# A change to a kernel

A Trainium2 kernel in raw Bass. Each change is traced through the code before it is run; then its result is given, and at the end why.

## The inputs

From the reference program:

~~~python
kernel_name = 'mk_gnn_preln_d4_gnn_r32_1e4fd7'
~~~

The reference program's inputs, by name, type and shape:

~~~text
x: float32 [3125, 256]
src: int32 [50000]
dst: int32 [50000]
edge_attr_64: float32 [50000, 64]
edge_weight: float32 [50000]
L1_gnn_Wq: float32 [256, 256]
L1_gnn_bq: float32 [256]
L1_gnn_Wk: float32 [256, 256]
L1_gnn_bk: float32 [256]
L1_gnn_Wv: float32 [256, 256]
L1_gnn_bv: float32 [256]
L1_gnn_We: float32 [256, 64]
L1_gnn_Wskip: float32 [256, 256]
L1_gnn_bskip: float32 [256]
L2_gnn_W0: float32 [256, 256]
L2_gnn_att_src0: float32 [1, 8, 32]
L2_gnn_att_dst0: float32 [1, 8, 32]
L2_gnn_b0: float32 [256]
L2_gnn_W1: float32 [64, 256]
L2_gnn_att_src1: float32 [1, 1, 64]
L2_gnn_att_dst1: float32 [1, 1, 64]
L2_gnn_b1: float32 [64]
L3_gnn_W: float32 [256, 256]
L3_gnn_W_e: float32 [64, 256]
L3_gnn_att_src: float32 [8, 32]
L3_gnn_att_dst: float32 [8, 32]
L3_gnn_att_edge: float32 [8, 32]
L3_gnn_bias: float32 [256]
L3_gnn_gamma: float32 [256]
L3_gnn_beta: float32 [256]
~~~

## The kernel

This version passes the check below. Parts that the changes do not touch are left out, as marked.

~~~python
from contextlib import ExitStack, contextmanager
import math
import numpy as np
import concourse.bass as bass
from concourse import mybir
F32 = mybir.dt.float32
I32 = mybir.dt.int32
BF16 = mybir.dt.bfloat16
ALU = mybir.AluOpType
ACT = mybir.ActivationFunctionType
AX = mybir.AxisListType
P = 125
N = 3125
ROWS = 128
NT = N // P
E = 50000
ET = E // P
D = 256
ED = 64
H = 8
C = D // H
# ... lines 22 to 34 left out
class Tally:
    def __init__(self, eng, sem, base=0):
        self.eng, self.sem, self.base, self.n = eng, sem, base, 0
    def up(self, ins):
        ins.then_inc(self.sem, 1)
        self.n += 1
    def then(self, ins):
        self.up(ins)
        self.eng.wait_ge(self.sem, self.base + self.n)
# ... lines 44 to 50 left out
        ph.sem = take
# ... lines 52 to 54 left out
def peeled(eng, count, body):
    body(0)
    with eng.Fori(1, count) as i:
        body(i)
# ... lines 59 to 68 left out
def constants_phase(nc, con):
    with phase(nc) as ph:
# ... lines 71 to 73 left out
        dv = ph.sem("c_dve")
        with nc.Block() as block:
            @block.gpsimd
            def _(pool):
                pool.iota(ii[:], [[1, 256]], base=0, channel_multiplier=0).then_inc(made, 1)
                pool.iota(pi[:], [[1, 1]], base=0, channel_multiplier=1).then_inc(made, 1)
# ... lines 80 to 89 left out
                c.then(dve.tensor_scalar(con["after"][:], con["iota"][:, 0:128], con["part"][:, 0:1], None, ALU.is_gt))
def rotation_list_phase(nc, con, w_e, src_e, dst_e, fields, prefixes, ends):
    with phase(nc) as ph:
        sb = lambda n, s, d=F32: ph.enter_context(nc.sbuf_tensor(n, s, d))
        sem = lambda n: ph.sem(n)
        ident, after, ones = con["ident"], con["after"], con["ones"]
# ... lines 96 to 107 left out
        (loaded, padset, filled, dv, angles, waves, versions, offsets, counted, spread, tabled, lined, listed) = (
            sem(f"l0_{n}") for n in ("loaded", "padset", "filled", "dve", "angles", "waves", "versions", "offsets",
                                     "counted", "spread", "tabled", "lined", "listed"))
        with nc.Block() as block:
            @block.sync
            def _(sp):
                sp.dma_start(srci[:], src_e).then_inc(loaded, 16)
                sp.dma_start(dsti[:], dst_e).then_inc(loaded, 16)
                sp.dma_start(w[:], w_e).then_inc(loaded, 16)
# ... lines 117 to 121 left out
                sp.dma_start(fields.rearrange("(p n) f -> p (n f)", p=P), pay[:].rearrange("p n f -> p (n f)")).then_inc(con["fields_kept"], 16)
# ... lines 123 to 129 left out
            def _(pe):
# ... lines 131 to 133 left out
                pe.matmul(ps_b[:, 0:ET], ones[0:1, 0:128], cum[:], start=True, stop=True).then_inc(spread, 1)
# ... lines 135 to 144 left out
            def _(dve):
                c = Tally(dve, dv)
                dve.wait_ge(loaded, 48)
# ... lines 148 to 160 left out
                dve.tensor_tensor(off[:], cum[:], col[:], ALU.subtract).then_inc(offsets, 1)
                c.then(dve.tensor_scalar(ti[:], w[:], 1 / (2 * math.pi), None, ALU.mult))
                c.then(dve.tensor_copy(ta[:], ti[:]))
                dve.wait_ge(spread, 1)
# ... lines 165 to 204 left out
                dve.tensor_tensor(pay[:, 0:ET, BETA], tc[:], tb[:], ALU.subtract).then_inc(listed, 1)
# ... lines 206 to 209 left out
def rotation_phase(nc, con, fields_of, prefixes, ends, MT, later_loads):
    with phase(nc) as ph:
        sb = lambda n, s, d=F32: ph.enter_context(nc.sbuf_tensor(n, s, d))
        sem = lambda n: ph.sem(n)
        ident, after, iota, iota1, part = (con[k] for k in ("ident", "after", "iota", "iota1", "part"))
        U = range(UB)
# ... lines 216 to 245 left out
        dv = sem("r_dve")
# ... lines 247 to 250 left out
        loaded = [sem(f"r_loaded{p}") for p in range(2)]
# ... lines 252 to 258 left out
        def count(eng):
            return eng.value_load(con["rounds"][0:1, 0:1], min_val=1, max_val=LIST_BLOCKS // (2 * UB) - 2)
        def following(i, p):
            return (i, 1) if p == 0 else (i + 1, 0)
        def started(i, p):
            return p == 1 or not opening(i)
# ... lines 265 to 270 stand in the diff
            def _(pool):
                STEPS_OF = 3
                def seek(m, q):
                    pool_wait(pool, sought, (m + 1) * UB)
                    pool.tensor_scalar(coli[:, q, :], sums[:, 0, :], 0.5, ET / 2, ALU.mult, ALU.add).then_inc(pl, 1)
                    pool.tensor_scalar(entry[:, 0, :], entry[:, 0, :], float(UB * FILL), None, ALU.add).then_inc(moved, 1)
# ... lines 277 to 280 left out
                def fetch(m, q):
# ... lines 282 to 284 left out
                    if not (isinstance(m, int) and m < 2):
# ... lines 286 to 289 left out
                    for u in U:
                        pool.indirect_dma_start(out=got[:, q, u, :], out_offset=None, in_=fields_of,
                                                in_offset=bass.IndirectOffsetOnAxis(ap=at[:, q, u:u + 1], axis=0)).then_inc(loaded[q], 32 // UB)
                def body(i):
                    for p in range(2):
                        m = 2 * i + p
                        fetch(m + 2, p)
                        seek(m + 3, 1 - p)
                seek(0, 0)
                pool.wait_ge(con["fields_kept"], 16)
# ... lines 300 to 304 left out
                peeled(pool, more + 1, body)
                for q in range(2):
                    pool_wait(pool, loaded[q], more * 32 + 64)
# ... lines 308 to 310 left out
            def _(dve):
                STEPS_OF = 26
                start = 1
                def fields(c, i, p):
                    dve.wait_ge(loaded[p], i * 32 + 32)
                    c.then(dve.tensor_tensor(second[:], entry[:, 2, :], got[:, p, :, PLACE], ALU.subtract))
                    c.up(dve.tensor_scalar(entry[:, 2, :], entry[:, 2, :], float(UB * FILL), None, ALU.add))
                    c.up(dve.tensor_scalar(first_w[:], second[:], 1.0, side[:, 0:1], ALU.subtract, ALU.mult))
# ... lines 319 to 323 left out
                    dve.wait_ge(dv, c.base + c.n)
# ... lines 325 to 328 left out
                def references(c, i, p, u):
                    if u == 0:
                        dve.wait_ge(writes, 2 * i + p + 1)
                        dve.wait_ge(rows, 2 * i + p + 1)
                        dve.wait_ge(dv, c.base + c.n)
# ... lines 334 to 339 left out
                def nearest(c, p):
                    dve.wait_ge(dv, c.base + c.n)
# ... lines 342 to 353 left out
                def gather(c, p):
                    dve.wait_ge(dv, c.base + c.n)
# ... lines 356 to 361 left out
                def close(c, p):
                    dve.wait_ge(dv, c.base + c.n)
                    dve.tensor_tensor(lower[:, p], lt[:, :, 0, :], lt[:, :, 1, :], ALU.add).then_inc(built, 1)
# ... lines 365 to 450 left out
            def _(act):
# ... lines 452 to 454 left out
                def lasts(m, q, u):
                    if u == 0:
                        act.wait_ge(judged, m + 1)
                    act.activation(apart[:, u, :], iota1[:], ACT.Abs, bias=fld[:, q, u, WR:WR + 1], scale=-1.0).then_inc(spaced, 1)
                    act.wait_ge(spaced, m * UB + u + 1)
                    act.activation(last[:, q, u, :], apart[:, u, :], ACT.Relu, bias=final[:, q, 0, u:u + 1], scale=final[:, q, 1, u:u + 1]).then_inc(lasted, 1)
# ... lines 461 to 463 left out
                def seek(m):
                    if not (isinstance(m, int) and m == 0):
                        act.wait_ge(moved, m)
                    for u in U:
                        act.activation(upto[:, u, :], ends[:], ACT.Sign, bias=entry[:, 0, u:u + 1], scale=-1.0, accum_out=sums[:, 0, u:u + 1]).then_inc(sought, 1)
                def fetch(m, i, q):
# ... lines 470 to 472 left out
                    for u in U:
                        act.activation(beneath[:, u, :], prefix[:, q, u, :], ACT.Sign, bias=entry[:, 1, u:u + 1], scale=-1.0, accum_out=sums[:, 1, u:u + 1]).then_inc(placed, 1)
                def body(i):
                    for p in range(2):
                        n = 2 * i + p
                        act.wait_ge(uset, n + 1)
                        for u in U:
                            act.copy(upper[:, u, :], ps_w[p][:, 256 + u * 128:384 + u * 128]).then_inc(evac[u], 1)
                        if started(i, p):
                            for u in U:
                                changes(n - 1, u)
                        for k in range(LEVELS - 1):
                            for u in U:
                                act.wait_ge(level[u], n * (LEVELS - 1) + k + 1)
                                if k < LEVELS - 2:
                                    act.copy(powers[:, k, u].rearrange("p a c -> p (a c)"), ps_n[u][:, 0:256]).then_inc(evac[u], 1)
                                else:
                                    act.copy(powers[:, k, u, 1, 0:64], ps_n[u][:, 128:192]).then_inc(evac[u], 1)
                            if started(i, p) and k in VERSIONS_AFTER:
                                changed(n - 1, VERSIONS_AFTER.index(k))
                            if k == 1:
                                fetch(n + 2, i + 1, p)
                            if k in (2, 4):
                                lasts(n, p, k // 2 - 1)
                            if k == 3:
                                seek(n + 3)
# ... lines 499 to 604 left out
STEPS = USED
assert STEPS % (4 * CH) == 0
SQ = STEPS // 4
# ... lines 608 to 610 left out
G = 4
# ... lines 612 to 615 left out
FIELD_AT = [0]
# ... lines 617 to 620 left out
RUN = 16
CHUNKS = STEPS // RUN
assert RUN * H == 128 and RUN == STAIRS * PAIR
HW = C + 1
MW = H * HW
RW = MW + H
LANE = RUN + 1
def graph_work(nc, ph, con, g, src2, dst2, dst_e, live, targets, a, w):
    sb = lambda n, s, d=F32: ph.enter_context(nc.sbuf_tensor(n, s, d))
    sem = lambda n: ph.sem(n)
    ident, ones, part = con["ident"], con["ones"], con["part"]
    B = NT - 1
# ... lines 633 to 648 left out
    folded, dv, iot, loaded, compared, counted, kset, gathered, turned = (
# ... lines 650 to 652 left out
    class work:
        @staticmethod
        def sync(sp):
# ... lines 656 to 666 left out
            spread = bass.AP(targets.tensor, targets.offset, [[P, SQ], [SQ * P, 4], [1, P]])
# ... lines 668 to 719 left out
        def stairs(dve, c):
            tg = trow[:].rearrange("a (r j) -> a r j", j=PAIR * STAIRS)[:, :, ::PAIR]
            c.then(dve.tensor_tensor(away[:], tg, tg[:, :, 0:1].to_broadcast([1, WORDS, STAIRS]), ALU.subtract))
            for j in range(STAIRS - 1, 0, -1):
                below = away[:, :, j - 1] if j > 1 else tg[:, :, 0]
                scale = float(1 << (FIELD_AT[j] - (FIELD_AT[j - 1] if j > 1 else 0)))
# ... lines 726 to 757 left out
        def close(dve, c):
            dve.wait_ge(nextset, 16)
            dve.tensor_tensor(lvn[:], lvn[:], lv[:], ALU.not_equal).then_inc(ended, 1)
# ... lines 761 to 769 left out
def dense_phase(nc, con, layer, X, acc, ntab, weight, width, bias, tables, base=None, settle=False, loads=(), graph=None, borders=None):
    U = 5
    GROUPS = NT // U
    with phase(nc) as ph:
        sb = lambda n, s, d=F32: ph.enter_context(nc.sbuf_tensor(f"d{layer}_{n}", s, d))
        sem = lambda n: ph.sem(f"d{layer}_{n}")
        ident = con["ident"]
        st = sb("st", [P, NT, 6])
        mean, dif, var, rstd, nb = (sb(n, [P, NT]) for n in ("mean", "dif", "var", "rstd", "nb"))
# ... lines 779 to 787 left out
        dv, spread, rooted, ready, hset, tset, tcopied, mmdone, evac = (
            sem(n) for n in ("dve", "spread", "rooted", "ready", "hset", "tset", "tcopied", "mmdone", "evac"))
        stored = [sem(f"stored{u}") for u in range(U)]
# ... lines 791 to 808 left out
        with nc.Block() as block:
# ... lines 810 to 941 left out
            def _(act):
# ... lines 943 to 951 left out
                def body(i):
                    act.wait_ge(ready, i + 1)
                    for u in range(U):
                        n = i * U + u
                        act.activation(normal(n, u), X[:, bass.ds(n, 1), :].rearrange("p a d -> p (a d)"), ACT.Relu,
                                       bias=nb[:, bass.ds(n, 1)], scale=rstd[:, bass.ds(n, 1)]).then_inc(hset, 1)
                    copied(i, 0)
                    copied(i, 1)
                    if not last(i):
                        root(i + 1)
                    for u in range(2, U):
                        copied(i, u)
                    if layer:
                        clear(i)
# ... lines 966 to 991 left out
                def body(i):
                    for u in range(U):
                        turn(i, u)
                        if u:
                            multiply(i, u - 1)
                    multiply(i, U - 1)
                    if work and i == 3:
                        work.turn(pe)
# ... lines 1000 to 1002 left out
            if stores:
                @block.sync
                def _(sp):
# ... lines 1006 to 1014 left out
                    def body(i):
                        for u in range(U):
                            n = i * U + u
                            if layer == 1:
                                sp.wait_ge(lined, n + 1)
                                sp.dma_start(tables[0][bass.ds(n * P, P), 0:D], stage[:, u, D:2 * D]).then_inc(stored[u], 16)
                                sp.dma_start(tables[0][bass.ds(n * P, P), D:D + MW], moved[:, u, :]).then_inc(stored[u], 16)
                            else:
                                sp.wait_ge(evac, n + 1)
                                sp.dma_start(tables[0][bass.ds(n * P, P), :], stage[:, u, :]).then_inc(stored[u], 16)
# ... lines 1025 to 1032 left out
                    for u in range(U):
                        sp.wait_ge(stored[u], 16 * stores * GROUPS)
                    if loads:
                        sp.wait_ge(brought, 16 * len(loads))
def load_stairs(eng, g, at):
    return eng.value_load(g["stairs"][0:1, bass.ds(at, 1)], min_val=0, max_val=(1 << 24) - 1)
# ... lines 1039 to 1044 left out
def load_attributes(nc, sp, i, b, word, attr, attr_t, done):
    first = (i * STAIRS - (word & 31)) * (PAIR * P)
    for v in range(GP):
# ... lines 1048 to 1050 left out
        sp.dma_start(attr[v], attr_t[:, bass.ds(edge, PAIR * P)]).then_inc(done, 16)
def load_borders(sp, borders, lane, flag, c, h, done):
    sp.dma_start(lane[:, h], borders[0][:, bass.ds(c, 1), :].rearrange("(o a) c x -> o a (c x)", o=1)).then_inc(done[h], 16)
    sp.dma_start(flag[:, h].rearrange("q a e -> q (a e)"), borders[1][:, bass.ds(c, 1), :].rearrange("q c x -> q (c x)")).then_inc(done[h], 16)
def blend_phase(nc, con, g, acc, queries, table, targets, attr_t, we, we3, edge_parts, borders):
    B = RUN // G
    LEAD = B + B // 2
    SCALE = 1.0 / math.sqrt(C)
    WIDE = D + MW
    with phase(nc) as ph:
        sb = lambda n, s, d=F32: ph.enter_context(nc.sbuf_tensor(f"b_{n}", s, d))
        sem = lambda n: ph.sem(f"b_{n}")
# ... lines 1063 to 1078 left out
        on, back = sb("on", [1, H, LANE]), sb("back", [1, H, LANE])
# ... lines 1080 to 1098 left out
        distant, mset, summed, added, dv, rescaled = (sem(n) for n in ("distant", "mset", "summed", "added", "dve", "rescaled"))
# ... lines 1100 to 1102 left out
        loaded, laned, kept = ([sem(f"{n}{k}") for k in range(2)] for n in ("loaded", "laned", "kept"))
# ... lines 1104 to 1114 left out
        def known(c, n):
            return isinstance(c, int) and c < n
        def ends_at(c, n):
            return isinstance(c, int) and c >= n
# ... lines 1119 to 1121 left out
        with nc.Block() as block:
# ... lines 1123 to 1126 left out
                def body(c, h):
                    pool_wait(pool, staged, c + 1)
                    for b in range(B):
                        if not known(c, 2):
                            pool_wait(pool, summed, (c - 2) * B + b + 1)
                        if b == B - 1 and not ends_at(c, CHUNKS - 1):
                            if not known(c, 1):
                                for k in range(B):
                                    pool.wait_ge(gathered[(1 - h) * B + k], (c - 1 - (1 - h)) * 8 * G + 16 * G)
                                pool.nop(nofuse=True)
                            stage(c + 1, 1 - h)
                        for u in range(G):
                            s = b * G + u
                            pool.indirect_dma_start(out=rows[:, h, s, :], out_offset=None, in_=table,
                                                    in_offset=bass.IndirectOffsetOnAxis(ap=istage[:, h, s:s + 1], axis=0)).then_inc(gathered[h * B + b], 16)
# ... lines 1142 to 1144 left out
            def _(sp):
# ... lines 1146 to 1149 left out
                def body(c, h):
                    if not known(c, 2):
                        keep(c - 2, h)
                        sp.wait_ge(broad, (c - 1) * B)
                        sp.wait_ge(peaked, c - 1)
                        sp.nop(nofuse=True)
                    sp.dma_start(places[:, h], targets[:, bass.ds(c * (RUN * P), RUN * P)].to_broadcast([P, RUN * P])).then_inc(loaded[h], 16)
                    load_borders(sp, borders, lane, flag, c, h, laned)
                    word = load_stairs(sp, g, c)
                    for b in range(B):
                        if not known(c, 1):
                            sp.wait_ge(parted, c * B + b - B + 1)
                            sp.nop(nofuse=True)
                        load_attributes(nc, sp, c, b, word, [attr[v * ED:(v + 1) * ED, b] for v in range(GP)], attr_t, attrset[b])
# ... lines 1164 to 1166 left out
                for h in range(2):
                    sp.wait_ge(kept[h], 16 * (CHUNKS // 2))
            @block.scalar
            def _(act):
                def turn(c, h, b):
                    n = c * B + b
                    k = b % 2
                    if b == 0:
                        act.wait_ge(loaded[h], (c - h) * 8 + 16)
# ... lines 1176 to 1178 left out
                    act.activation(x, places[:, h, b * G * P:(b + 1) * G * P], ACT.Abs, bias=minus[0:P, :]).then_inc(broad, 1)
                    act.wait_ge(broad, n + 1)
                    act.activation(x, x, ACT.Relu, scale=-1.0, bias=con["ones"][0:P, 0:1]).then_inc(hot_ts, 1)
                def spot(c, h, b):
# ... lines 1183 to 1185 left out
                    for u in range(G):
                        act.activation(hot[:, h, b * G + u, :], con["iota"][0:P, 0:P], ACT.Abs, scale=-1.0,
                                       bias=g["dstl"][:, bass.ds(n * G + u, 1)]).then_inc(distant, 1)
                    act.wait_ge(distant, (n + 1) * G)
                    x = hot[:, h, b * G:(b + 1) * G]
                    act.activation(x, x, ACT.Relu, scale=-1.0, bias=con["ones"][0:P, 0:1]).then_inc(hotset, 1)
# ... lines 1192 to 1197 left out
                def body(c, h):
                    chain = not ends_at(c, CHUNKS - 1)
                    for b in range(B):
                        here, ahead, hence = (block_at(c, h, b + k) for k in (LEAD, LEAD + 1, 1))
                        if here:
                            ask(*here, 0)
                        if b == 0 and not known(c, 0):
                            act.wait_ge(gapped, c + 1)
                            act.activation(weight[:], gap[:], ACT.Exp, scale=SCALE).then_inc(weighed, 1)
                        if ahead:
                            turn(*ahead)
                        if here:
                            ask(*here, 1)
                        if b == B - 1 and chain:
                            act.wait_ge(fading, c + 2)
                            act.activation(fade[:, 1], fade[:, 0], ACT.Exp, scale=SCALE).then_inc(faded, 1)
                        if hence:
                            spot(*hence)
# ... lines 1216 to 1223 left out
            def _(pe):
                def ask(c, h, b, v, word):
                    n = c * B + b
                    t = node_tiles(nc, word, b)[v]
# ... lines 1228 to 1251 left out
                def part(c, h, b):
# ... lines 1253 to 1255 left out
                    for w in range(PAIR):
                        at = MW + w * GP * H
                        mm = pe.matmul(ps_o[0:P, at:at + GP * H], attr[:, b, w * P:(w + 1) * P], split[:].rearrange("q v h -> q (v h)"), start=True, stop=True)
                    mm.then_inc(parted, 1)
                def total(c, h, b):
                    n = c * B + b
                    pe.wait_ge(hotset, n + 1)
                    pe.wait_ge(mset, n + 1)
                    for u in range(G):
                        at = u // PAIR * 512
# ... lines 1266 to 1277 stand in the diff
                        if b == B - 2 and chain:
                            pe.wait_ge(scored, (c + 2) * B)
                            pe.transpose(peak_t, score[:, 1 - h].rearrange("p s h -> p (s h)"), ident[0:P, 0:P]).then_inc(turned, 1)
                        if here:
                            ask(*here, 1, word)
                            keys(*here, 1)
# ... lines 1284 to 1303 left out
                word = load_stairs(pe, g, 0)
                for b in range(LEAD - B):
                    ask(0, 0, b, 0, word)
                    keys(0, 0, b, 0)
                    ask(0, 0, b, 1, word)
# ... lines 1309 to 1312 left out
            def _(dve):
                STEPS_OF = 8
                BEGUN = 5
                def offer(c, h, b):
# ... lines 1317 to 1322 left out
                    v = mine[:, :, D:].rearrange("p u (h c) -> p u h c", h=H)[:, :, :, 0:C]
                    dve.tensor_tensor(v, v, k.rearrange("p (u h c) -> p u h c", u=G, h=H), ALU.add).then_inc(used, 1)
                def judge(c, h, b):
# ... lines 1326 to 1328 left out
                    dve.tensor_reduce(score[:, h, b * G:(b + 1) * G, :], products, AX.X, ALU.add).then_inc(scored, 1)
# ... lines 1330 to 1341 left out
                def add(c, h, b, word, v):
# ... lines 1343 to 1351 left out
                    dve.tensor_tensor(row, row, ps_o[0:P, v * 512:v * 512 + MW], ALU.add).then_inc(added, 1)
                def body(c, h):
# ... lines 1354 to 1359 left out
                    for b in range(B):
# ... lines 1361 to 1392 left out
                        if b == B - 1 and chain:
                            dve.wait_ge(returned, e + 1)
                            dve.tensor_tensor(gap[:], score[:, 1 - h], most_e.rearrange("p (s h) -> p s h", h=H), ALU.subtract).then_inc(gapped, 1)
                        if here:
                            judge(*here)
                        if b == B - 2 and chain:
# ... lines 1399 to 1407 left out
                            dve.wait_ge(dv, k.base + k.n)
# ... lines 1409 to 1431 left out
                word = load_stairs(dve, g, CHUNKS - 1)
                for v in range(GP):
                    add(CHUNKS - 1, (CHUNKS - 1) % 2, B - 1, word, v)
def attend_phase(nc, con, g, layer, acc, ntab, table, targets, borders, edge_parts=None, asides=()):
    own = layer == 2
    nw = 2 * H if own else H
    mw = RW if own else MW
    B = RUN // G
    RING = 3
    LEAD = 2 * B
    assert CHUNKS % RING == 1
    with phase(nc) as ph:
        sb = lambda n, s, d=F32: ph.enter_context(nc.sbuf_tensor(f"t{layer}_{n}", s, d))
        sem = lambda n: ph.sem(f"t{layer}_{n}")
# ... lines 1446 to 1460 left out
        on, back = sb("on", [1, H, LANE]), sb("back", [1, H, LANE])
# ... lines 1462 to 1482 left out
        mset, summed, added, dv, rescaled, begun, holding = (sem(n) for n in ("mset", "summed", "added", "dve", "rescaled", "begun", "holding"))
        aside = sem("aside")
        gathered = [sem(f"gathered{k}") for k in range(RING * B)]
        loaded, laned, partset = ([sem(f"{n}{k}") for k in range(RING)] for n in ("loaded", "laned", "partset"))
# ... lines 1487 to 1498 left out
        def known(c, n):
            return isinstance(c, int) and c < n
        def ends_at(c, n):
            return isinstance(c, int) and c >= n
# ... lines 1503 to 1507 left out
        with nc.Block() as block:
# ... lines 1509 to 1516 left out
                def body(c, r, i):
                    pool_wait(pool, staged, c + 1)
                    for b in range(B):
                        if not known(c, RING):
                            pool_wait(pool, summed, (c - RING) * B + b + 1)
                        if b == B - 1 and not ends_at(c, CHUNKS - 1):
                            stage(*later(c, r, i, 1))
                        for u in range(G):
                            s = b * G + u
                            pool.indirect_dma_start(out=rows[:, r, s, :], out_offset=None, in_=table,
                                                    in_offset=bass.IndirectOffsetOnAxis(ap=istage[:, r, s:s + 1], axis=0)).then_inc(gathered[r * B + b], 16)
# ... lines 1528 to 1530 left out
            def _(sp):
                def body(c, r, i):
                    if not known(c, RING):
                        sp.wait_ge(broad, (c - RING + 1) * B)
                        sp.nop(nofuse=True)
                    sp.dma_start(places[:, r], targets[:, bass.ds(c * (RUN * P), RUN * P)].to_broadcast([P, RUN * P])).then_inc(loaded[r], 16)
                    if not known(c, RING):
                        sp.wait_ge(peaked, c - RING + 1)
                        sp.nop(nofuse=True)
                    load_borders(sp, borders, lane, flag, c, r, laned)
                    if edge_parts is not None:
                        sp.dma_start(parts[:, r].rearrange("p s h -> p (s h)"), edge_parts[bass.ds(c, 1)].rearrange("a p x -> (a p) x")).then_inc(partset[r], 16)
                rounds(sp, body)
            @block.scalar
            def _(act):
                def turn(c, r, i, b):
                    n = c * B + b
                    if b == 0:
                        act.wait_ge(loaded[r], i * 16 + 16)
# ... lines 1550 to 1552 left out
                    act.activation(x, places[:, r, b * G * P:(b + 1) * G * P], ACT.Abs, bias=minus[0:P, :]).then_inc(broad, 1)
                    act.wait_ge(broad, n + 1)
                    act.activation(x, x, ACT.Relu, scale=-1.0, bias=con["ones"][0:P, 0:1]).then_inc(hot_ts, 1)
                def spot(c, r, i, b):
# ... lines 1557 to 1559 left out
                    for u in range(G):
                        act.activation(hot[:, r, b * G + u, :], con["iota"][0:P, 0:P], ACT.Abs, scale=-1.0,
                                       bias=g["dstl"][:, bass.ds(n * G + u, 1)]).then_inc(distant, 1)
                    act.wait_ge(distant, (n + 1) * G)
                    x = hot[:, r, b * G:(b + 1) * G]
                    act.activation(x, x, ACT.Relu, scale=-1.0, bias=con["ones"][0:P, 0:1]).then_inc(hotset, 1)
                def body(c, r, i):
                    chain = not known(c, -1) and not ends_at(c, CHUNKS - 1)
                    for b in range(B):
                        ahead, hence = (block_at(c, r, i, b + k) for k in (LEAD + 1, 2))
                        if b == 2 and chain:
                            act.wait_ge(fading, c + 2)
                            act.activation(fade[:, 1], fade[:, 0], ACT.Exp).then_inc(faded, 1)
                        if ahead:
                            turn(*ahead)
                        if b == 3 and chain:
                            act.wait_ge(gapped, c + 2)
                            act.activation(weight, gap[:, 0], ACT.Exp).then_inc(weighed, 1)
                            if own:
                                act.activation(loopw[:], gap[:, 1], ACT.Exp).then_inc(weighed, 1)
                        if hence:
                            spot(*hence)
# ... lines 1582 to 1585 left out
            def _(pe):
# ... lines 1587 to 1609 left out
                def body(c, r, i):
                    chain = not known(c, -1) and not ends_at(c, CHUNKS - 1)
                    fresh = not ends_at(c, CHUNKS - 2)
                    word = load_stairs(pe, g, c + 2) if fresh else None
                    for b in range(B):
                        if chain and b == 0:
                            pe.wait_ge(scored, c + 2)
                            pe.transpose(peak_t, peak[:].rearrange("p s h -> p (s h)"), ident[0:P, 0:P]).then_inc(turned, 1)
                        if chain and b == 1:
                            pe.wait_ge(scanned, c + 2)
                            pe.transpose(ends_row[:, 0:128], head[:, P - 1:P], ident[:])
                            pe.transpose(ends_row[:, 128:256], tail[:, 0:1], ident[:]).then_inc(rowed, 1)
                        if chain and b == 2:
                            pe.wait_ge(begun, c + 2)
                            pe.matmul(starts[:, 0:1], begins[:, 0].rearrange("a s h -> a (s h)"), unit[:], start=True, stop=True)
                            pe.matmul(starts[:, 1:2], begins[:, 1].rearrange("a s h -> a (s h)"), unit[:], start=True, stop=True).then_inc(colled, 1)
                        if chain and b == 3:
                            pe.wait_ge(hotset, (c + 1) * B + 1)
                            pe.wait_ge(peaked, c + 2)
                            pe.matmul(factor, hot[0:1, (r + 1) % RING, 0, :], fade[:, 2], start=True, stop=True)
                            pe.transpose(most_e, most[:], ident[:]).then_inc(returned, 1)
                        if fresh:
                            expand(*later(c, r, i, 2), b, word)
                        if not known(c, 0):
                            total(c, r, i, b)
# ... lines 1635 to 1637 left out
            def _(dve):
# ... lines 1639 to 1673 left out
                def body(c, r, i):
# ... lines 1675 to 1681 left out
                    for b in range(B):
                        last = block_at(c, r, i, b - 1)
                        if not known(c, 0):
                            if b == 0:
                                dve.wait_ge(weighed, (c + 1) * (2 if own else 1))
# ... lines 1687 to 1694 left out
                        if chain and b == 3:
# ... lines 1696 to 1699 left out
                            dve.tensor_tensor(gap[:, 0], score[:], steps, ALU.subtract).then_inc(gapped, 1)
# ... lines 1701 to 1715 left out
                        if chain and b == 1:
# ... lines 1717 to 1725 left out
                            dve.wait_ge(dv, k.base + k.n)
# ... lines 1727 to 1729 left out
                            k.then(dve.tensor_tensor(fade[:, 0], on[:, :, 0], fade[:, 0], ALU.subtract))
# ... lines 1731 to 1739 left out
                    if not ends_at(c, CHUNKS - 2):
                        assert rate(*later(c, r, i, 2)) == (3 if own else 2)
# ... lines 1742 to 1745 left out
                s = Tally(dve, dv)
# ... lines 1747 to 1751 left out
                if asides:
                    dve.wait_ge(aside, len(asides) * NT)
                word = load_stairs(dve, g, CHUNKS - 1)
                add(CHUNKS - 1, 0, CHUNKS // RING, B - 1, word)
def attention_end_phase(nc, con, X, acc, table):
    U = 5
# ... lines 1758 to 1764 stand in the diff
        with nc.Block() as block:
            @block.sync
            def _(sp):
# ... lines 1768 to 1776 stand in the diff
            def _(act):
                def body(i):
                    for u in range(U):
                        act.wait_ge(low, i * U + u + 1)
                        act.activation(neg[:, u, :], neg[:, u, :], ACT.Exp).then_inc(powered, 1)
                peeled(act, NT // U, body)
            @block.vector
            def _(dve):
                c = Tally(dve, dv)
                c.then(dve.tensor_tensor(inv[:], acc[:, :, 0:MW].rearrange("p n (h c) -> p n h c", h=H)[:, :, :, C], acc[:, :, MW:RW], ALU.add))
                c.then(dve.tensor_scalar(alone[:], inv[:], 0.5, None, ALU.is_lt))
                c.up(dve.tensor_tensor(ws[:], acc[:, :, MW:RW], alone[:], ALU.add))
                c.then(dve.scalar_tensor_tensor(inv[:], inv[:], 1e-16, alone[:], ALU.add, ALU.add))
                c.then(dve.reciprocal(inv[:], inv[:]))
                c.then(dve.tensor_tensor(ws[:], ws[:], inv[:], ALU.mult))
                start = c.n
                PER = 3 * U
                def body(i):
                    c = Tally(dve, dv, i * PER + start)
# ... lines 1796 to 1802 stand in the diff
                                               acc[:, bass.ds(n, 1), 0:MW].rearrange("p a (h c) -> p (a h) c", h=H)[:, :, 0:C],
                                               inv[:, bass.ds(n, 1), :].rearrange("p a h -> p (a h)").unsqueeze(2).to_broadcast([P, H, C]), ALU.mult))
                        dve.wait_ge(loaded[u], 16 * i + 16)
                        c.up(dve.tensor_tensor(m.rearrange("p (h c) -> p h c", h=H), m.rearrange("p (h c) -> p h c", h=H),
# ... lines 1807 to 1813 stand in the diff
                    for u in range(U):
                        z = zs[:, u, :]
                        dve.wait_ge(powered, i * U + u + 1)
                        dve.scalar_tensor_tensor(z, z, 0.0, neg[:, u, :], ALU.max, ALU.add).then_inc(elu[u], 1)
                    for u in range(U):
                        n = i * U + u
                        x = X[:, bass.ds(n, 1), :].rearrange("p a d -> p (a d)")
                        dve.wait_ge(elu[u], i + 1)
                        dve.scalar_tensor_tensor(x, zs[:, u, :], -1.0, x, ALU.add, ALU.add).then_inc(done, 1)
                peeled(dve, NT // U, body)
def final_phase(nc, con, X, acc, base, gamma, out):
    U = 5
    with phase(nc) as ph:
# ... lines 1827 to 1837 stand in the diff
                t = Tally(dve, scaled)
                t.then(dve.tensor_scalar(inv[:], acc[:, :, 0:MW].rearrange("p n (h c) -> p n h c", h=H)[:, :, :, C], 1e-16, None, ALU.add))
                t.then(dve.reciprocal(inv[:], inv[:]))
                m = lambda n: acc[:, bass.ds(n, 1), 0:MW].rearrange("p a (h c) -> p (a h) c", h=H)[:, :, 0:C]
                z = lambda n: base[:, bass.ds(n, 1), :].rearrange("p a d -> p (a d)")
                def gauge(i):
                    for u in range(U):
                        n = i * U + u
                        dve.tensor_tensor(m(n), m(n), inv[:, bass.ds(n, 1), :].rearrange("p a h -> p (a h)").unsqueeze(2).to_broadcast([P, H, C]), ALU.mult).then_inc(scaled, 1)
                    for u in range(U):
                        n = i * U + u
                        dve.wait_ge(scaled, i * (2 * U) + u + 3)
                        dve.tensor_tensor(z(n).rearrange("p (h c) -> p h c", h=H), z(n).rearrange("p (h c) -> p h c", h=H), m(n), ALU.add).then_inc(scaled, 1)
                    for u in range(U):
                        n = i * U + u
                        dve.wait_ge(scaled, i * (2 * U) + U + u + 3)
                        dve.bn_stats(st[:, bass.ds(n, 1), :].rearrange("p a s -> p (a s)"), z(n)).then_inc(dv, 1)
                peeled(dve, NT // U, gauge)
                dve.wait_ge(dv, NT)
                c = Tally(dve, dv, NT)
                me, mo = st[:, :, 1], st[:, :, 4]
# ... lines 1859 to 1905 stand in the diff
        dram = lambda n, r, c: nc.dram_tensor(n, (r, c), F32, kind="Internal").ap()
        con = {k: sb("con_" + k, [128, n]) for k, n in
               (("ident", 128), ("iota", 256), ("iota1", 256), ("after", 128), ("ones", 128), ("part", 2))}
        con["rounds"] = sb("con_rounds", [1, 1], I32)
        w = {"l2": sb("wt2", [128, 2, D + 2 * H]), "l3": sb("wt3", [128, 2, D + 2 * H]),
             "we3": sb("we3", [128, H]), "x": sb("x", [P, NT, D])}
        X = w["x"]
        fields, prefixes = dram("rotation_fields", P * (ET + 1), FIELDS), dram("rotation_prefixes", ET + 1, P)
        constants_phase(nc, con)
        for n in ("x_brought", "w_brought", "fields_kept"):
            con[n] = ctx.enter_context(nc.semaphore(n))
        rows = lambda x: x.rearrange("(a p) n -> p a n", p=128)
        later = [(X[:], a["x"].rearrange("(n p) d -> p n d", p=P), con["x_brought"])]
# ... lines 1919 to 1923 left out
        targets = nc.dram_tensor("targets", (1, STEPS * P), BF16, kind="Internal").ap()
        with ExitStack() as lists:
# ... lines 1926 to 1930 left out
            dense_phase(nc, con, 0, X, None, None, MT, ROT, None, [],
                        graph=lambda ph: graph_work(nc, ph, con, g, rows2(a["src"]), rows2(a["dst"]), a["dst_e"], live, targets, a, w))
        acc = sb("acc", [P, NT, RW])
        lanes = nc.dram_tensor("lanes", (2, CHUNKS * H * LANE), BF16, kind="Internal").ap()
        flags = nc.dram_tensor("flags", (128, CHUNKS * 2 * P), BF16, kind="Internal").ap()
        borders = (lanes.rearrange("a (c x) -> a c x", x=H * LANE), flags.rearrange("q (c x) -> q c x", x=2 * P))
        edge_parts = nc.dram_tensor("edge_parts", (CHUNKS, P, RUN * H), F32, kind="Internal").ap()
        with ExitStack() as first:
            fsb = lambda n, s, d=F32: first.enter_context(nc.sbuf_tensor(n, s, d))
            we1, asks = fsb("we1", [128, D]), fsb("queries", [P, NT, D])
            t1 = dram("table_kv", N, D + MW)
            with ExitStack() as dense:
# ... lines 1943 to 1946 left out
                dense_phase(nc, con, 1, X, acc, asks, w1, 4 * D, b1, [t1], loads=loads, borders=(live, lanes, flags))
            blend_phase(nc, con, g, acc, asks, t1, targets, a["attr_t"], we1, w["we3"], edge_parts, borders)
        for k in ("b2", "b3", "gamma", "beta"):
            w[k] = sb("row_" + k, [P, D])
        ntab, base = sb("node_scores", [P, NT, 2 * H]), sb("base", [P, NT, D])
# ... lines 1952 to 1987 left out
~~~

## The check

Each version is built for the chip and then run in the instruction-level simulator with its race detector on. The run must end, and the outputs must be finite and agree with the reference within bounds. A version can fail by a data race, a semaphore race, a deadlock, NaN or inf, wrong values, a read of memory that it has not written, or a refusal by the build. The simulator fills memory that was never written with NaN and refuses most reads of bytes that still belong to an earlier tile.

## Change 1, to the kernel above

~~~diff
--- before.py
+++ after.py
@@ -265,6 +265,7 @@
         with nc.Block() as block:
             @block.sync
             def _(sp):
+                sp.wait_ge(con["fields_kept"], 16)
                 for to, at, brought in later_loads:
                     sp.dma_start(to, at).then_inc(brought, 16)
             @block.gpsimd
@@ -1266,12 +1267,18 @@
                         mm = pe.matmul(ps_o[0:P, at:at + MW], hot[:, h, b * G + u, :], rows[0:P, h, b * G + u, D:WIDE],
                                        start=u % PAIR == 0, stop=u % PAIR == PAIR - 1)
                     mm.then_inc(summed, 1)
+                ahead = {}
                 def body(c, h):
                     chain = not ends_at(c, CHUNKS - 1)
-                    words = [None if ends_at(c + k, CHUNKS) else load_stairs(pe, g, c + k) for k in (1, 2)]
+                    if h == 0 or known(c, 0):
+                        ahead[1] = None if ends_at(c + 1, CHUNKS) else load_stairs(pe, g, c + 1)
+                    else:
+                        ahead[1] = ahead[2]
                     for b in range(B):
                         here = block_at(c, h, b + LEAD)
-                        word = words[(b + LEAD) // B - 1]
+                        if (b + LEAD) % B == 0:
+                            ahead[2] = None if ends_at(c + 2, CHUNKS) else load_stairs(pe, g, c + 2)
+                        word = ahead[(b + LEAD) // B]
                         if here:
                             ask(*here, 0, word)
                             keys(*here, 0)
@@ -1758,7 +1765,8 @@
     with phase(nc) as ph:
         sb = lambda n, s, d=F32: ph.enter_context(nc.sbuf_tensor(f"e_{n}", s, d))
         sem = lambda n: ph.sem(f"e_{n}")
-        h2, neg, zs = sb("h2", [P, U, D]), sb("neg", [P, U, D]), sb("zs", [P, U, D])
+        h2, neg, zs = sb("h2", [P, NT, D]), sb("neg", [P, U, D]), sb("zs", [P, U, D])
+        own = lambda n: h2[:, bass.ds(n, 1), :].rearrange("p a d -> p (a d)")
         ws, inv, alone = sb("ws", [P, NT, H]), sb("inv", [P, NT, H]), sb("alone", [P, NT, H])
         dv, low, powered, done = (sem(n) for n in ("dve", "low", "powered", "done"))
         loaded, elu = ([sem(f"{n}{u}") for u in range(U)] for n in ("loaded", "elu"))
@@ -1768,9 +1776,7 @@
                 def body(i):
                     for u in range(U):
                         n = i * U + u
-                        if not isinstance(i, int):
-                            sp.wait_ge(done, n - U + 1)
-                        sp.dma_start(h2[:, u, :].rearrange("p (h c) -> p h c", h=H),
+                        sp.dma_start(own(n).rearrange("p (h c) -> p h c", h=H),
                                      table[bass.ds(n * P, P), 0:MW].rearrange("p (h c) -> p h c", h=H)[:, :, 0:C]).then_inc(loaded[u], 16)
                 peeled(sp, NT // U, body)
             @block.scalar
@@ -1796,7 +1802,7 @@
                     for u in range(U):
                         n = i * U + u
                         z = zs[:, u, :]
-                        m = h2[:, u, :]
+                        m = own(n)
                         if not isinstance(i, int):
                             dve.wait_ge(done, n - U + 1)
                         c.up(dve.tensor_tensor(z.rearrange("p (h c) -> p h c", h=H),
@@ -1807,7 +1813,7 @@
                                                  ws[:, bass.ds(n, 1), :].rearrange("p a h -> p (a h)").unsqueeze(2).to_broadcast([P, H, C]), ALU.mult))
                     dve.wait_ge(dv, c.base + 2 * U)
                     for u in range(U):
-                        c.up(dve.tensor_tensor(zs[:, u, :], zs[:, u, :], h2[:, u, :], ALU.add))
+                        c.up(dve.tensor_tensor(zs[:, u, :], zs[:, u, :], own(i * U + u), ALU.add))
                     for u in range(U):
                         dve.wait_ge(dv, c.base + 2 * U + u + 1)
                         dve.tensor_scalar(neg[:, u, :], zs[:, u, :], 0.0, None, ALU.min).then_inc(low, 1)
@@ -1827,11 +1833,9 @@
         sb = lambda n, s, d=F32: ph.enter_context(nc.sbuf_tensor(f"f_{n}", s, d))
         sem = lambda n: ph.sem(f"f_{n}")
         st = sb("st", [P, NT, 6])
-        mean, dif, var, rstd, nb = (sb(n, [P, NT]) for n in ("mean", "dif", "var", "rstd", "nb"))
-        y = sb("y", [P, U, D])
+        mean, dif, var, rstd = (sb(n, [P, NT]) for n in ("mean", "dif", "var", "rstd"))
         inv = sb("inv", [P, NT, H])
-        dv, spread, rooted, ready, normed, done, scaled = (sem(n) for n in ("dve", "spread", "rooted", "ready", "normed", "done", "scaled"))
-        stored = [sem(f"stored{u}") for u in range(U)]
+        dv, spread, rooted, centred, done, scaled, stored = (sem(n) for n in ("dve", "spread", "rooted", "centred", "done", "scaled", "stored"))
         with nc.Block() as block:
             @block.vector
             def _(dve):
@@ -1859,47 +1863,36 @@
                 c.up(dve.tensor_tensor(mean[:], me, mo, ALU.add))
                 c.up(dve.tensor_tensor(dif[:], me, mo, ALU.subtract))
                 c.then(dve.tensor_tensor(var[:], st[:, :, 2], st[:, :, 5], ALU.add))
-                c.up(dve.tensor_scalar(mean[:], mean[:], 0.5, None, ALU.mult))
+                c.then(dve.tensor_scalar(mean[:], mean[:], 0.5, None, ALU.mult))
                 c.then(dve.scalar_tensor_tensor(dif[:], dif[:], 0.25, dif[:], ALU.mult, ALU.mult))
                 c.then(dve.scalar_tensor_tensor(var[:], var[:], 1.0 / D, dif[:], ALU.mult, ALU.add))
                 dve.tensor_scalar(var[:], var[:], EPS, None, ALU.add).then_inc(spread, 1)
+                def centre(i):
+                    for u in range(U):
+                        n = i * U + u
+                        dve.scalar_tensor_tensor(z(n), z(n), mean[:, bass.ds(n, 1)], gamma[:], ALU.subtract, ALU.mult).then_inc(centred, 1)
+                peeled(dve, NT // U, centre)
                 dve.wait_ge(rooted, 1)
                 c.then(dve.reciprocal(rstd[:], dif[:]))
-                dve.scalar_tensor_tensor(nb[:], mean[:], -1.0, rstd[:], ALU.mult, ALU.mult).then_inc(ready, 1)
-                start = NT + c.n
-                def body(i):
-                    c = Tally(dve, dv, i * U + start)
-                    for u in range(U):
-                        dve.wait_ge(normed, i * U + u + 1)
-                        c.up(dve.tensor_tensor(y[:, u, :], y[:, u, :], gamma[:], ALU.mult))
+                dve.wait_ge(centred, NT)
+                def close(i):
                     for u in range(U):
                         n = i * U + u
-                        dve.wait_ge(dv, c.base + u + 1)
-                        dve.tensor_tensor(y[:, u, :], y[:, u, :], X[:, bass.ds(n, 1), :].rearrange("p a d -> p (a d)"), ALU.add).then_inc(done, 1)
-                peeled(dve, NT // U, body)
+                        dve.scalar_tensor_tensor(z(n), z(n), rstd[:, bass.ds(n, 1)], X[:, bass.ds(n, 1), :].rearrange("p a d -> p (a d)"), ALU.mult, ALU.add).then_inc(done, 1)
+                peeled(dve, NT // U, close)
             @block.scalar
             def _(act):
                 act.wait_ge(spread, 1)
                 act.activation(dif[:], var[:], ACT.Sqrt).then_inc(rooted, 1)
-                act.wait_ge(ready, 1)
-                def body(i):
-                    for u in range(U):
-                        n = i * U + u
-                        if not isinstance(i, int):
-                            act.wait_ge(stored[u], 16 * i)
-                        act.activation(y[:, u, :], base[:, bass.ds(n, 1), :].rearrange("p a d -> p (a d)"), ACT.Identity,
-                                       bias=nb[:, bass.ds(n, 1)], scale=rstd[:, bass.ds(n, 1)]).then_inc(normed, 1)
-                peeled(act, NT // U, body)
             @block.sync
             def _(sp):
                 def body(i):
                     for u in range(U):
                         n = i * U + u
                         sp.wait_ge(done, n + 1)
-                        sp.dma_start(out[bass.ds(n * P, P), :], y[:, u, :]).then_inc(stored[u], 16)
+                        sp.dma_start(out[bass.ds(n * P, P), :], base[:, bass.ds(n, 1), :].rearrange("p a d -> p (a d)")).then_inc(stored, 16)
                 peeled(sp, NT // U, body)
-                for u in range(U):
-                    sp.wait_ge(stored[u], 16 * (NT // U))
+                sp.wait_ge(stored, 16 * NT)
 def program(nc, a, out):
     with ExitStack() as ctx:
         sb = lambda n, s, d=F32: ctx.enter_context(nc.sbuf_tensor(n, s, d))
~~~

### Trace

1. Inventory.
 - Hunk 1: the rotation sync queue gains `sp.wait_ge(con["fields_kept"], 16)` ahead of `later_loads`.
 - Hunk 2: blend PE replaces `words` with a dict `ahead`, and the chunk c+2 word is loaded partway through.
 - Hunks 3 to 6 (attention_end): `h2` grows from [P, U, D] to [P, NT, D] and is reached through `own(n)`. The sync queue loses `sp.wait_ge(done, n - U + 1)`. `loaded[u]` stays at U = 5 semaphores.
 - Hunks 7 and 8 (final_phase): `y`, `nb`, `ready`, `normed` and `stored[u]` go. `centred` and a single `stored` come. The result is built in place in `base`.

2. Hunk 1. Can the wait hang? The printed producer is `sp.dma_start(fields..., pay...).then_inc(con["fields_kept"], 16)` in the list phase, which is traced before this phase. The gpsimd queue already waits for the same semaphore and value. A second waiter takes nothing from the count. The loads that follow are only delayed, and their `brought` semaphores are unchanged.

3. Hunk 2, index arithmetic. RUN = 16 and G = 4 give B = 4 and LEAD = 6. For b = 0, 1, 2, 3, (b+6)//4 is 1, 1, 2, 2, the same chunk offsets that `words[... - 1]` chose. (b+6)%4 == 0 holds only at b = 2, so `ahead[2]` is loaded exactly before its first use.

4. Hunk 2, the carried value. Is `ahead[1] = ahead[2]` the right word?
 - The two blocks asked before the body, `range(LEAD - B)`, fit a first call at c = -1. There `known(-1, 0)` is true, so word 0 is loaded, and word 1 at b = 2.
 - At (0, 0), h == 0 reloads word 1, then word 2 at b = 2.
 - At (1, 1), `ahead[1]` is word 2 = c+1.
 - In a middle pair (2i, 0), (2i+1, 1), the value 2i+2 is loaded in the first and used in the second.
 - At c = CHUNKS-2 the c+2 word is None, and at CHUNKS-1 no block remains ahead.

 The loop that calls the body is left out. The h == 0 reload suits pairs that start at h = 0 inside one trip, and nothing printed contradicts that. `stairs` is only read here, as before.

5. Hunk 3, space. `h2` grows from 5·256·4 = 5120 to 25·256·4 = 25600 bytes per partition. The printed large tensors nearby are X 25600, acc 25·272·4 = 27200, base 25600, h2 25600, and neg and zs 5120 each. With constants and weights that is roughly 130 KB. The tensors in `g` are partly unseen, but some 80 KB would have to hide there to reach the limit. No refusal is supported.

6. Hunk 4, overwriting. Each n has its own `own(n)` slice, so removing the `done` wait leaves no slot overwritten while still in use. As a write-after-read question the removal is sound.

7. Hunk 4, the count. The removed wait also spaced the increments. What does each `loaded[u]` see now?
 - Sync issues n = 0 to 24 with no wait between them. `.then_inc(loaded[u], 16)` is hit for u = 0 by n = 0, 5, 10, 15, 20.
 - The reader is `dve.wait_ge(loaded[u], 16 * i + 16)`: for u = 0 it needs 16 at i = 0, 32 at i = 1, and 80 at i = 4.
 - Before the change, the DMA for n = 5 was issued only after `done` >= 1. DVE reached that only after its wait for 16 and its use of tile 0, so a single DMA was in flight per semaphore.
 - Now n = 0 and n = 5 can both be in flight while DVE waits for 16.

8. Can the 16 be made of mixed increments? The Trainium skill's DMA page says each engine taking part posts its own +1, the sequencer posts the remaining 16 − k at once, and completion on one issuing queue is not FIFO. It names this very case: two DMAs in flight on one semaphore let the wait for the first pass on the second's increments. With 125 partitions as the slowest dim, k = 5, so 11 arrive at issue. Two issues give 22, which is at least 16 with no data landed. At i = 0 DVE may then read `own(0)` early. At a middle trip i = 2 the wait for 48 can be met by parts of tiles 10, 15 and 20. At the last trip i = 4, 80 is the full sum, so only that trip is safe.

9. Does another line order it? The later `dve.wait_ge(done, n - U + 1)` guards `zs` only and holds back DVE, not sync. No printed line of this body holds sync back: it now contains only the five `dma_start` calls. The suspicion stands: a wait that different increments can meet, and behind it an unordered DVE read-modify-write of `m` against the DMA write.

10. Hunks 5 and 6. `m = own(n)` and the add `own(i * U + u)` name the same slices as the load. The counts in `c` are unchanged (3·U per trip).

11. Hunk 8, mean. `centre` reads `mean` as a scalar operand. The halving is now `c.then`, so it has completed before the following ops. The `c.then` after the `var` op precedes the EPS add, and `var` reaches ScalarE through `spread`.

12. Hunk 8, in-place base. `dve.wait_ge(dv, NT)` shows all 25 `bn_stats` reads finished before `centre` overwrites z(n). `dve.wait_ge(centred, NT)` is a full count before `close` reads z. `c.then(dve.reciprocal(rstd[:], dif[:]))` waits after `rooted`. The algebra, (z − mean)·gamma·rstd + X, equals the old result.

13. Hunk 8, stores. Sync waits `done` >= n+1 from one in-order DVE stream, then reads base[n], which nothing rewrites. All 25 stores share `stored`, but its only wait is the full 16·25 = 400, which no partial mixture can meet. This sharing is safe, unlike `loaded[u]`. The waits for `ready` and `normed` left together with their producers.

14. Weighing. The rotation wait, the PE words and the final phase hold on the printed lines. The fault met is in attention_end: several unwaited loads share each `loaded[u]` while DVE waits for intermediate multiples of 16. A detector that checks which increments can meet a wait should report this whatever the data timing. A data race on `h2` is its shadow and ranks second. The forecast is a semaphore race.

Verdict before the run: it fails with a semaphore race (chance of passing: 9 in 100).

### Result

The version failed with a semaphore race.

~~~text
SemaphoreRace: DVE (I-14861) waits for semaphore $107 e_loaded0 >= 16, which can be met by SP (I-14718) (incremented it to 16) and also by SP (I-14742) (incremented it to 32): on hardware the wait may pass after either.
~~~

## Trying a fix

Step 8 found it. `e_loaded0` is `loaded[0]`; DVE's `>= 16` is trip 0's wait, and SP's increments to 16 and 32 belong to n = 0 and n = 5. Each load needs its predecessor on that semaphore landed before issue; no wait on DVE's `done` is needed.

~~~diff
--- before.py
+++ after.py
@@ -1777,4 +1777,6 @@
                     for u in range(U):
                         n = i * U + u
+                        if not isinstance(i, int):
+                            sp.wait_ge(loaded[u], 16 * i)
                         sp.dma_start(own(n).rearrange("p (h c) -> p h c", h=H),
                                      table[bass.ds(n * P, P), 0:MW].rearrange("p (h c) -> p h c", h=H)[:, :, 0:C]).then_inc(loaded[u], 16)
~~~

Trip i issues on `loaded[u]` only after its first 16·i increments, so later ones follow everything that DVE's 16·i + 16 counts. At i = 1 sync needs 16, which n = u alone supplies, so it cannot hang. Space and totals stay, and `own(n)` is still never reused. The remaining risk is a fault in `final_phase`, which runs after this point; its full waits on `centred` and `stored` look sound. Chance of passing: 90 in 100.

The patched version passed the check.

The pass confirms that the message is gone and that no fault showed in `final_phase`; the patched version was not run on a chip. The patch cures the fault. It gives up several loads in flight on one `loaded[u]`: each waits for the previous trip's load, though still not for DVE. Leaving sync free and letting DVE wait for `16 * (NT // U)` is another place to mend, at the cost of overlap with the loads. No hunk was tested alone.

## Why change 1 failed

The Trainium skill's DMA page decides the case: with two DMAs in flight on one semaphore, an intermediate wait can pass before the first has landed. In the passing kernel the deleted `sp.wait_ge(done, n - U + 1)` protected that wait, because `done` rises only after DVE has passed it. A chip could be harmed: DVE could multiply `own(0)` before its data arrives (not run).

The trace in hindsight. The forecast was right. Steps 7 to 9 decided it, and they hold: the reuse of `loaded[0]`, the count of 22 against a wait for 16, and the absence of a line holding sync back. Recounted: k = 5, 11 at issue, the final 80 and 400, the word offsets 1, 1, 2, 2, and about 130 KB per partition. Step 4 rested on the left-out loop that calls the blend body, and step 5 on partly unseen tensors; the patched version keeps both edits, which settles them for the build and the simulator only. The data race on `h2`, ranked second, is closed there too: DVE's count for a tile can no longer be filled by a later load's increments.

To carry over. When a change gives every DMA its own destination and drops the back-pressure wait, check whether that wait also kept one DMA in flight per semaphore. If intermediate counts are still awaited, each such wait can be met by a later load's increments, unless that load is ordered after the wait or after the increments that the wait counts. A wait for the full sum of all the loads on the semaphore is safe without either.
